# A change to a kernel

A Trainium2 kernel in Tile for eight cores. Each change is traced through the code before it is run; then its result is given, and at the end why.

## The inputs

From the reference program:

~~~python
kernel_name = 'mk_xattn_seq_d1_seqx_r4_088bf2'
~~~

The reference program's inputs, by name, type and shape, before any split over the cores:

~~~text
x: bfloat16 [8, 112, 320]
ctx_2048: bfloat16 [8, 375, 512]
fside_S_0: bfloat16 [112]
L0_xattn_W_q: bfloat16 [320, 320]
L0_xattn_W_k: bfloat16 [512, 320]
L0_xattn_W_v: bfloat16 [512, 320]
L0_xattn_W_k_ip: bfloat16 [512, 320]
L0_xattn_W_v_ip: bfloat16 [512, 320]
L0_xattn_W_out: bfloat16 [320, 320]
L0_xattn_b_out: bfloat16 [320]
~~~

## The kernel

This version passes the check below.

~~~python
import numpy as np
import ml_dtypes
from concourse import mybir
from concourse.libnrt import PhysicalAddress, get_dma_mask_from_physical, logical_to_physical_core_id
BF = mybir.dt.bfloat16
F32 = mybir.dt.float32
ACT = mybir.ActivationFunctionType
ALU = mybir.AluOpType
AX = mybir.AxisListType
ET = mybir.EngineType
S, C, T, E = 112, 320, 375, 512
H, DH, NT = 20, 16, 4
TX = T - NT
TP = 384
TCH = [(0, 128), (128, 128), (256, 115)]
TROW = [128, 128, 119]
COFF = [0, 128, 192]
CORES = ("core_a", "core_b", "hbm")
BANK = 2048
W4 = 4 * S
QP = W4 + 16
OP = 8 * S + 16
OCH = [(0, 0), (64, 64), (192, 0)]
G1H = 12
LO, HI = 1e-15, 1e15
IPLIM = 40.0
GC = 3 * H + H * NT
def input_shard_spec():
    return {"x": (CORES, None, None), "ctx_2048": (CORES, None, None)}
def _consts():
    m = np.zeros((128, 10), np.float32)
    p = np.arange(128)
    m[:, 0] = 0.25 * ((p // 16) % 2 == 0)
    m[:, 1] = 0.25 * ((p // 16) % 2 == 1)
    m[p, 2 + p // 16] = 1.0
    return m
def kernel(tc, ins, outs):
    nc = tc.nc
    x, ctx, fs = ins["x"], ins["ctx_2048"], ins["fside_S_0"]
    wq, wk, wv = ins["L0_xattn_W_q"], ins["L0_xattn_W_k"], ins["L0_xattn_W_v"]
    wki, wvi, wo, bo = (ins["L0_xattn_W_k_ip"], ins["L0_xattn_W_v_ip"],
                        ins["L0_xattn_W_out"], ins["L0_xattn_b_out"])
    out = outs[0]
    cst_d = nc.inline_tensor(_consts().astype(ml_dtypes.bfloat16), name="cst")
    V, A, P, M = nc.vector, nc.scalar, nc.gpsimd, nc.tensor
    with tc.sbuf_pool(name="sb", bufs=1) as sb, tc.psum_pool(name="ps", bufs=1) as ps:
        def st(shape, dt, name):
            return sb.tile(shape, dt, name=name)
        cnt = [0]
        def pt(bank, shape, dt=F32):
            cnt[0] += 1
            return ps.tile(shape, dt, name=f"ps{cnt[0]}", tag=f"ps{cnt[0]}", offset=bank * BANK)
        cst = st([128, 10], BF, "cst_s")
        hm = st([128, 2], F32, "hm")
        ident = st([128, 128], BF, "ident")
        cx = st([128, 3, E], BF, "cx")
        xs = st([S, C], BF, "xs")
        wqs = st([128, 3, C], BF, "wqs")
        wos = st([128, 3, C], BF, "wos")
        wks = st([128, 4, C], BF, "wks")
        wvs = st([128, 4, C], BF, "wvs")
        wkis = st([128, 4, C], BF, "wkis")
        wvis = st([128, 4, C], BF, "wvis")
        fss = st([S, 1], BF, "fss")
        bos = st([1, C], BF, "bos")
        warm = st([128, 512], BF, "warm")
        tiny = st([128, 1], F32, "tiny")
        textT = st([128, 4, TP], BF, "textT")
        xT = st([128, 3, S], BF, "xT")
        qB = st([128, 2, 3, S], BF, "qB")
        kT = st([128, 3, TP], BF, "kT")
        G = st([128, 3, TX], BF, "G")
        VA = st([128, 3, H, DH + 1 + NT], BF, "VA")
        ones = st([128, 128], BF, "ones")
        eall = st([128, 3, 3, OP], BF, "eall")
        pall = st([128, 5, 3, QP], BF, "pall")
        kB = st([128, 3, 32], BF, "kB")
        vB = st([128, 3, 80], BF, "vB")
        ipn = st([128, NT], F32, "ipn")
        ipr = st([128, NT], F32, "ipr")
        ipp = st([128, 2, 3, NT], F32, "ipp")
        tip = st([128, 3, NT], F32, "tip")
        gm = st([S, GC], BF, "gm")
        cl = st([S, H, 4], F32, "cl")
        bad = st([1, 1], mybir.dt.int32, "bad")
        ipsq = st([128, 4, NT], BF, "ipsq")
        cm = st([128, H], F32, "cm")
        ipa = st([S, H, NT], F32, "ipa")
        vw = [st([128, C], BF, f"vw{g}") for g in range(2)]
        txt = st([S, H, DH], BF, "txt")
        pip = [st([S, 128], BF, f"pip{g}") for g in range(2)]
        fsf = st([S, 1], F32, "fsf")
        txtT = st([128, 3, S], BF, "txtT")
        pipT = [st([128, S], BF, f"pipT{g}") for g in range(2)]
        mine = st([S, C], BF, "mine")
        r4 = lambda w: w[:, :].rearrange("(c p) f -> p c f", p=128)
        for i, q in ((0, nc.sync), (1, nc.scalar), (2, nc.sync)):
            n = TROW[i]
            q.dma_start(out=cx[0:n, i, :], in_=ctx[0, i * 128:i * 128 + n, :])
        nc.scalar.dma_start(out=wks[:], in_=r4(wk))
        nc.sync.dma_start(out=xs[:], in_=x[0])
        nc.sync.dma_start(out=cst[:], in_=cst_d[:, :])
        nc.sync.dma_start(out=wqs[:, 0:2, :], in_=wq[0:256, :].rearrange("(c p) f -> p c f", p=128))
        nc.sync.dma_start(out=wqs[64:128, 2, :], in_=wq[256:320, :])
        nc.sync.dma_start(out=wvs[:], in_=r4(wv))
        nc.sync.dma_start(out=wkis[:], in_=r4(wki))
        nc.sync.dma_start(out=wvis[:], in_=r4(wvi))
        nc.sync.dma_start(out=wos[:, 0, :], in_=wo[0:128, :])
        nc.sync.dma_start(out=wos[64:128, 1, :], in_=wo[128:192, :])
        nc.sync.dma_start(out=wos[:, 2, :], in_=wo[192:320, :])
        nc.sync.dma_start(out=fss[:], in_=fs[:].unsqueeze(1))
        nc.sync.dma_start(out=bos[:], in_=bo[:].unsqueeze(0))
        V.memset(warm[:], 0.0)
        V.memset(tiny[:], 1.0)
        P.memset(ident[:], 1.0)
        P.affine_select(ident[:], ident[:], pattern=[[-1, 128]], compare_op=ALU.is_equal, fill=0.0,
                        base=0, channel_multiplier=1)
        P.memset(textT[:, :, T:TP], 0.0)
        P.memset(wqs[0:64, 2, :], 0.0)
        P.memset(ones[:], 1.0)
        P.memset(cm[:], -0.5)
        P.tensor_copy(hm[:], cst[:, 0:2])
        P.memset(VA[:, :, :, DH:DH + 1], 1.0)
        P.memset(eall[:, 0:2, :, 8 * S:], 0.0)
        P.memset(eall[:, 2, :, W4:W4 + 16], 0.0)
        P.memset(vB[:], 0.0)
        P.memset(pall[:, :, :, W4:], 0.0)
        P.memset(wos[0:64, 1, :], 0.0)
        P.memset(pip[0][:], 0.0)
        P.memset(pip[1][:], 0.0)
        P.memset(vw[0][:], 0.0)
        P.memset(vw[1][:], 0.0)
        with tc.manual_schedule(engines={ET.PE, ET.Activation, ET.DVE}):
            A.preload_act_table_set("natural_log_exp_and_others")
            A.activation(tiny[:], tiny[:], ACT.Exp)
            wp = pt(7, [128, 512])
            for _ in range(5):
                M.matmul(wp[:], lhsT=warm[:, 0:128], rhs=warm[:], start=True, stop=True)
            for i in range(3):
                n = TROW[i]
                p = pt(i, [128, 4, 128], BF)
                for c in range(4):
                    M.transpose(p[:, c, 0:n], cx[0:n, i, c * 128:(c + 1) * 128], ident[0:n, 0:n])
                (A.copy if i == 1 else V.tensor_copy)(textT[:, :, i * 128:i * 128 + n], p[:, :, 0:n])
            M.matmul(wp[:], lhsT=warm[:, 0:128], rhs=warm[:], start=True, stop=True)
            def kt(j, b):
                p = pt(b, [128, TP])
                for c in range(4):
                    M.matmul(p[:], lhsT=wks[:, c, COFF[j]:COFF[j] + 128], rhs=textT[:, c, :], start=c == 0, stop=c == 3)
                A.copy(kT[:, j, :], p[:])
            def gram(i, b):
                o, n = TCH[i]
                p = pt(b, [128, T - o])
                for c in range(4):
                    M.matmul(p[0:n, :], lhsT=textT[:, c, o:o + n], rhs=textT[:, c, o:T], start=c == 0, stop=c == 3)
                V.tensor_copy(G[0:n, i, o:o + n], p[0:n, 0:n])
                V.tensor_copy(tip[0:n, i, :], p[0:n, TX - o:])
                if i < 2:
                    A.mul(G[0:n, i, o + n:TX], p[0:n, n:TX - o], 2.0)
            def ipnorm():
                n2p = pt(7, [128, NT])
                for c in range(4):
                    M.matmul(n2p[:], lhsT=ones[:], rhs=ipsq[:, c, :], start=c == 0, stop=c == 3)
                V.tensor_scalar(ipn[:], n2p[:], 1e-24, 4.0, ALU.max, ALU.mult)
                P.tensor_tensor(ipr[:], ipn[:], cm[:, 0:NT], ALU.pow)
            def rnd(o, i):
                r0 = 2 if o == 2 else 0
                nr = 4 - r0
                p = pt(r0, [128, nr, 512])
                for r in range(r0, 4):
                    M.matmul(p[:, r - r0, 0:2 * S].rearrange("p (e s) -> p e s", e=2), lhsT=kT[32 * r:32 * r + 32, o, i * 128:i * 128 + 128],
                             rhs=qB[32 * r:32 * r + 32, :, o, :], start=True, stop=True)
                n = TCH[i][1]
                A.activation(eall[0:n, o, i, 0:nr * 2 * S].rearrange("p (r f) -> p r f", r=nr), p[0:n, :, 0:2 * S], ACT.Exp)
            def vproj(i, b):
                o, n = TCH[i]
                p = pt(b, [128, C])
                for c in range(4):
                    M.matmul(p[0:n, :], lhsT=textT[:, c, o:o + n], rhs=wvs[:, c, :], start=c == 0, stop=c == 3)
                V.tensor_copy(VA[0:n, i, :, 0:DH], p[0:n, :].rearrange("p (h d) -> p h d", h=H))
                P.tensor_tensor(VA[0:n, i, :, DH + 1:], tip[0:n, i, :].unsqueeze(1).broadcast_to([n, H, NT]),
                                ipr[0:n, :].unsqueeze(1).broadcast_to([n, H, NT]), ALU.mult)
            def eT(q, i, n):
                b = (q % 2) * W4
                return eall[0:n, q // 2, i, b:b + W4]
            def y(q, jj):
                oj, nj = TCH[jj]
                p = pt(4 + jj, [128, W4])
                for i in range(jj + 1):
                    n = TCH[i][1]
                    M.matmul(p[0:nj, :], lhsT=G[0:n, i, oj:oj + nj], rhs=eT(q, i, n), start=i == 0, stop=i == jj)
                V.tensor_tensor(pall[0:nj, q, jj, 0:W4], eT(q, jj, nj), p[0:nj, :], ALU.mult)
            def av(q, a, a0):
                for h in range(4):
                    b = (q % 2) * W4 + h * S
                    for i in range(3):
                        n = TCH[i][1]
                        M.matmul(a[:, a0 + h, 0:21], lhsT=eall[0:n, q // 2, i, b:b + 128], rhs=VA[0:n, i, 4 * q + h, :], start=i == 0, stop=i == 2)
            def nn(q, a, a0, ii=(0, 1, 2)):
                for h in range(4):
                    for i in ii:
                        n = TCH[i][1]
                        M.matmul(a[:, a0 + h, 21:22], lhsT=pall[0:n, q, i, h * S:h * S + 128], rhs=ones[0:n, 0:1], start=i == 0, stop=i == 2)
            def ipproj():
                p = pt(7, [128, 2, 3, NT])
                for g, w in ((0, wkis), (1, wvis)):
                    for j in range(3):
                        o = OCH[j][0] if g else COFF[j]
                        for c in range(4):
                            M.matmul(p[:, g, j, :], lhsT=w[:, c, o:o + 128], rhs=textT[:, c, TX:T], start=c == 0, stop=c == 3)
                V.tensor_copy(ipp[:], p[:])
                for j in range(3):
                    for g in range(2):
                        lo = OCH[j][1] if g else 0
                        nh = (128 - lo) // 16
                        c0 = 4 * (OCH[j][0] + lo) // 16
                        d = vB[lo:128, j, c0:c0 + nh * NT] if g else kB[:, j, :]
                        h0 = 2 + lo // 16
                        P.tensor_tensor(
                            d.rearrange("p (h m) -> p h m", m=NT),
                            ipp[lo:128, g, j, :].unsqueeze(1).broadcast_to([128 - lo, nh, NT]),
                            cst[lo:128, h0:h0 + nh].unsqueeze(2).broadcast_to([128 - lo, nh, NT]), ALU.mult)
            def ipscore():
                p = pt(7, [S, H * NT])
                for j in range(3):
                    k0 = 16 if j == 2 else 0
                    for e in range(2):
                        M.matmul(p[:, 32 * j:32 * j + 32 - k0], lhsT=qB[:, e, j, :], rhs=kB[:, j, k0:], start=e == 0, stop=e == 1)
                V.tensor_copy(ipa[:].rearrange("p h m -> p (h m)"), p[:])
                V.tensor_scalar(cl[:], ipa[:], -IPLIM, IPLIM, ALU.max, ALU.min)
                V.tensor_tensor(gm[:, 3 * H:].rearrange("p (h m) -> p h m", m=NT), cl[:], ipa[:], ALU.is_equal)
            def vwmm(g, b):
                h0, nh = (0, G1H) if g == 0 else (G1H, H - G1H)
                p = pt(b, [128, C])
                for j in range(3):
                    M.matmul(p[0:nh * NT, :], lhsT=vB[:, j, h0 * NT:(h0 + nh) * NT], rhs=wos[:, j, :], start=j == 0, stop=j == 2)
                A.copy(vw[g][0:nh * NT, :], p[0:nh * NT, :])
            class Grp:
                def __init__(self, g, h0, nh, a, tag=""):
                    self.g, self.h0, self.nh, self.a = g, h0, nh, a
                    t = lambda name, shape: st(shape, F32, f"{name}{g}{tag}")
                    self.D, self.D2, self.L, self.y, self.dn = (t(k, [S, nh]) for k in ("D", "D2", "L", "y", "dn"))
                    self.cl = t("cl", [S, nh, 2])
                    self.sm = t("sm", [S, nh, NT])
                def bc(self, v):
                    return v.unsqueeze(2).broadcast_to([S, self.nh, NT])
                def dd(self):
                    V.tensor_copy(self.D[:], self.a[0:S, :, DH])
                def rd(self):
                    V.reciprocal(self.dn[:], self.D[:])
                    V.scalar_tensor_tensor(self.D2[:], self.D[:], 1e-24, self.D[:], ALU.mult, ALU.mult)
                def text(self):
                    V.tensor_tensor(txt[:, self.h0:self.h0 + self.nh, :], self.a[0:S, :, 0:DH],
                                    self.dn[:].unsqueeze(2).broadcast_to([S, self.nh, DH]), ALU.mult)
                def rsq(self, h0, nh):
                    A.activation(self.L[:, h0:h0 + nh], self.a[0:S, h0:h0 + nh, 21], ACT.Ln)
                    A.activation(self.y[:, h0:h0 + nh], self.L[:, h0:h0 + nh], ACT.Exp, scale=-0.5)
                def good(self):
                    v = self.a[0:S, :, DH:22:21 - DH]
                    g = gm[:, 3 * self.h0:3 * (self.h0 + self.nh)].rearrange("p (h k) -> p h k", k=3)
                    V.tensor_scalar(self.cl[:], v, LO, HI, ALU.max, ALU.min)
                    V.tensor_tensor(g[:, :, 0:2], self.cl[:], v, ALU.is_equal)
                    V.tensor_tensor(g[:, :, 2], self.cl[:, :, 1], self.D2[:], ALU.is_ge)
                def sem(self):
                    V.tensor_tensor(self.sm[:], self.a[0:S, :, 17:21], self.bc(self.y[:]), ALU.mult)
                def add(self):
                    V.tensor_tensor(self.sm[:], self.sm[:], ipa[:, self.h0:self.h0 + self.nh, :], ALU.add)
                    A.activation(self.sm[:], self.sm[:], ACT.Exp)
                def tot(self):
                    V.tensor_reduce(self.dn[:], self.sm[:], AX.X, ALU.add)
                def inv(self):
                    V.reciprocal(self.dn[:], self.dn[:])
                def prob(self):
                    V.scalar_tensor_tensor(pip[self.g][:, 0:self.nh * NT].rearrange("p (h m) -> p h m", m=NT),
                                           self.sm[:], fsf[:, 0:1], self.bc(self.dn[:]), ALU.mult, ALU.mult)
            tf = txt[:].rearrange("p h d -> p (h d)")
            def res(po):
                for k in range(2):
                    f = slice(160 * k, 160 * k + 160)
                    M.matmul(po[k][:], lhsT=ident[0:S, 0:S], rhs=xs[:, f], start=True, stop=False)
                    M.matmul(po[k][:], lhsT=ones[0:1, 0:S], rhs=bos[:, f], start=False, stop=False)
            def acc(po, l, r, stop=False):
                for k in range(2):
                    M.matmul(po[k][:], lhsT=l, rhs=r[:, 160 * k:160 * k + 160], start=False, stop=stop)
            def outT(b, src, dst, eng):
                p = pt(b, [128, len(src), S], BF)
                for j, t in enumerate(src):
                    M.transpose(p[:, j, :], t, ident[0:S, 0:S])
                for j, t in enumerate(dst):
                    eng(t, p[:, j, :])
            V.tensor_tensor(ipsq[:], textT[:, :, TX:T], textT[:, :, TX:T], ALU.mult)
            kt(0, 4)
            p = pt(3, [128, 3, S], BF)
            for j in range(3):
                M.transpose(p[:, j, :], xs[:, COFF[j]:COFF[j] + 128], ident[0:S, 0:S])
            V.tensor_copy(xT[:], p[:])
            gram(2, 5)
            q0 = pt(7, [128, S])
            q1 = pt(6, [128, 2, S])
            for j in range(3):
                for k in range(3):
                    M.matmul(q1[:, j - 1, :] if j else q0[:], lhsT=wqs[:, k, COFF[j]:COFF[j] + 128], rhs=xT[:, k, :],
                             start=k == 0, stop=k == 2)
            for e in range(2):
                V.tensor_scalar(qB[:, e, 0, :], q0[:], hm[:, e:e + 1], None, ALU.mult)
            gram(0, 4)
            rnd(0, 0)
            for e in range(2):
                A.activation(qB[:, e, 1:3, :], q1[:], ACT.Copy, scale=hm[:, e:e + 1])
            gram(1, 7)
            kt(1, 5)
            rnd(0, 1)
            kt(2, 6)
            ipnorm()
            vproj(0, 4)
            rnd(0, 2)
            vproj(1, 5)
            vproj(2, 6)
            rnd(1, 0)
            y(0, 0), y(0, 1)
            ipproj()
            rnd(1, 1)
            y(0, 2)
            y(1, 0)
            rnd(1, 2)
            y(1, 1)
            ipscore()
            rnd(2, 0)
            y(1, 2)
            a1 = pt(7, [128, G1H, 22])
            av(0, a1, 0)
            nn(0, a1, 0)
            rnd(2, 1)
            y(2, 0), y(2, 1)
            rnd(2, 2)
            av(1, a1, 4)
            nn(1, a1, 4)
            y(2, 2)
            a2 = pt(0, [128, H - G1H, 22])
            av(3, a2, 0)
            y(3, 0), y(3, 1)
            av(2, a1, 8)
            nn(2, a1, 8)
            g1 = Grp(0, 0, G1H, a1)
            g2 = Grp(1, G1H, H - G1H, a2)
            g1.rsq(0, G1H)
            y(3, 2)
            g1.dd()
            g1.rd()
            g1.text()
            av(4, a2, 4)
            y(4, 0)
            g1.sem()
            g1.add()
            y(4, 1)
            nn(3, a2, 0)
            g2.rsq(0, 4)
            g1.tot()
            g1.inv()
            y(4, 2)
            vwmm(0, 1)
            V.tensor_copy(fsf[:], fss[:])
            g1.prob()
            g1.good()
            g2.dd()
            po = [pt(2 + k, [S, 160]) for k in range(2)]
            res(po)
            nn(4, a2, 4)
            g2.rsq(4, 4)
            vwmm(1, 1)
            outT(4, [tf[:, 0:128], pip[0][:]], [txtT[:, 0, :], pipT[0][:]], A.copy)
            g2.sem()
            g2.rd()
            g2.add()
            g2.text()
            outT(5, [tf[:, 64:192], tf[:, 192:320]], [txtT[:, 1, :], txtT[:, 2, :]], A.copy)
            g2.good()
            acc(po, txtT[:, 0, :], wos[:, 0, :])
            acc(po, pipT[0][:], vw[0][:])
            g2.tot()
            g2.inv()
            fp = pt(6, [1, GC])
            M.matmul(fp[:], lhsT=ones[0:S, 0:1], rhs=gm[:], start=True, stop=True)
            for j in (1, 2):
                acc(po, txtT[:, j, :], wos[:, j, :])
            g2.prob()
            with nc.allow_low_precision(reason="small integer counts"):
                V.tensor_reduce(bad[:], fp[:], AX.X, ALU.add)
            outT(7, [pip[1][:]], [pipT[1][:]], V.tensor_copy)
            acc(po, pipT[1][:], vw[1][:], stop=True)
            A.copy(mine[:, 0:160], po[0][:])
            V.tensor_copy(mine[:, 160:320], po[1][:])
        every = st([S, 7, C], BF, "every")
        P.memset(every[:], 0.0)
        nc.scalar.dma_start(out=out[0], in_=mine[:])
        with tc.collective(replica_groups=[list(range(8))], shared_outs=[every[:]], sems=1) as cc:
            (recv,) = cc.sems
            for arm in tc.SwitchCoreId([ET.Pool]):
                me, node = arm.logical % 8, arm.node_id_4
                phys = [logical_to_physical_core_id(arm.logical - me + r, node) for r in range(8)]
                mask = [get_dma_mask_from_physical(f, phys[0]) for f in phys]
                if me:
                    root = PhysicalAddress.from_phys(phys[0], node_id=node)
                    cc.remote_dma(every[:, me - 1, :], mine[:], remote_sem=recv, pid=root.pnc, routing_id=root.rid,
                                  dma_engine_mask=mask[me])
                else:
                    cc.wait_entry_barrier(synchronizes=[every[:]])
                    cc.wait_inc(recv, sum(m.bit_count() for m in mask[1:]), acquire=[every[:]])
        nc.sync.dma_start(out=out[1:8].rearrange("b s c -> s b c"), in_=every[:])
~~~

## The check

Each version is built for the chip and then run in the instruction-level simulator with its race detector on. The run must end, and the outputs must be finite and agree with the reference within bounds. A version can fail by a data race, a semaphore race, a deadlock, NaN or inf, wrong values, a read of memory that it has not written, or a refusal by the build. The simulator fills memory that was never written with NaN and refuses most reads of bytes that still belong to an earlier tile. Tile gives a tile its slot at its first write; tiles of one tag take their slots in the order in which the code first writes them, while other ready work may be reordered; a deadlock over slots is found when the kernel is built.

## Change 1, to the kernel above

~~~diff
--- before.py
+++ after.py
@@ -21,7 +21,7 @@
 QP = W4 + 16
 OP = 8 * S + 16
 OCH = [(0, 0), (64, 64), (192, 0)]
-G1H = 12
+G1H = 8
 LO, HI = 1e-15, 1e15
 IPLIM = 40.0
 GC = 3 * H + H * NT
@@ -69,7 +69,7 @@
         xT = st([128, 3, S], BF, "xT")
         qB = st([128, 2, 3, S], BF, "qB")
         kT = st([128, 3, TP], BF, "kT")
-        G = st([128, 3, TX], BF, "G")
+        G = st([128, 3, T], BF, "G")
         VA = st([128, 3, H, DH + 1 + NT], BF, "VA")
         ones = st([128, 128], BF, "ones")
         eall = st([128, 3, 3, OP], BF, "eall")
@@ -79,7 +79,7 @@
         ipn = st([128, NT], F32, "ipn")
         ipr = st([128, NT], F32, "ipr")
         ipp = st([128, 2, 3, NT], F32, "ipp")
-        tip = st([128, 3, NT], F32, "tip")
+        gw = [st([128, T - i * 128], BF, f"gw{i}") for i in range(2)]
         gm = st([S, GC], BF, "gm")
         cl = st([S, H, 4], F32, "cl")
         bad = st([1, 1], mybir.dt.int32, "bad")
@@ -116,6 +116,10 @@
         P.affine_select(ident[:], ident[:], pattern=[[-1, 128]], compare_op=ALU.is_equal, fill=0.0,
                         base=0, channel_multiplier=1)
         P.memset(textT[:, :, T:TP], 0.0)
+        for i in range(2):
+            P.memset(gw[i][:, 0:128], 1.0)
+            P.memset(gw[i][:, 128:TX - i * 128], 2.0)
+            P.memset(gw[i][:, TX - i * 128:], 1.0)
         P.memset(wqs[0:64, 2, :], 0.0)
         P.memset(ones[:], 1.0)
         P.memset(cm[:], -0.5)
@@ -143,42 +147,54 @@
                     M.transpose(p[:, c, 0:n], cx[0:n, i, c * 128:(c + 1) * 128], ident[0:n, 0:n])
                 (A.copy if i == 1 else V.tensor_copy)(textT[:, :, i * 128:i * 128 + n], p[:, :, 0:n])
             M.matmul(wp[:], lhsT=warm[:, 0:128], rhs=warm[:], start=True, stop=True)
+            def cols(w, c, j):
+                if j < 2:
+                    return w[:, c, 128 * j:128 * j + 128]
+                return w[:, c, 256:320].unsqueeze(1).broadcast_to([128, 2, 64])
             def kt(j, b):
                 p = pt(b, [128, TP])
                 for c in range(4):
-                    M.matmul(p[:], lhsT=wks[:, c, COFF[j]:COFF[j] + 128], rhs=textT[:, c, :], start=c == 0, stop=c == 3)
-                A.copy(kT[:, j, :], p[:])
+                    M.matmul(p[:], lhsT=cols(wks, c, j), rhs=textT[:, c, :], start=c == 0, stop=c == 3)
+                (V.tensor_copy if j else A.copy)(kT[:, j, :], p[:])
             def gram(i, b):
                 o, n = TCH[i]
                 p = pt(b, [128, T - o])
                 for c in range(4):
                     M.matmul(p[0:n, :], lhsT=textT[:, c, o:o + n], rhs=textT[:, c, o:T], start=c == 0, stop=c == 3)
-                V.tensor_copy(G[0:n, i, o:o + n], p[0:n, 0:n])
-                V.tensor_copy(tip[0:n, i, :], p[0:n, TX - o:])
                 if i < 2:
-                    A.mul(G[0:n, i, o + n:TX], p[0:n, n:TX - o], 2.0)
+                    V.tensor_tensor(G[0:n, i, o:], p[0:n, :], gw[i][0:n, :], ALU.mult)
+                else:
+                    V.tensor_copy(G[0:n, i, o:], p[0:n, :])
             def ipnorm():
-                n2p = pt(7, [128, NT])
+                n2p = pt(2, [128, NT])
                 for c in range(4):
                     M.matmul(n2p[:], lhsT=ones[:], rhs=ipsq[:, c, :], start=c == 0, stop=c == 3)
                 V.tensor_scalar(ipn[:], n2p[:], 1e-24, 4.0, ALU.max, ALU.mult)
                 P.tensor_tensor(ipr[:], ipn[:], cm[:, 0:NT], ALU.pow)
             def rnd(o, i):
-                r0 = 2 if o == 2 else 0
-                nr = 4 - r0
-                p = pt(r0, [128, nr, 512])
-                for r in range(r0, 4):
-                    M.matmul(p[:, r - r0, 0:2 * S].rearrange("p (e s) -> p e s", e=2), lhsT=kT[32 * r:32 * r + 32, o, i * 128:i * 128 + 128],
+                tt = [0, 0, 1, 1] if (o, i) == (2, 0) else [i] * 4
+                p = pt(0, [128, 4, 512])
+                rr = range(2, 4) if (o, i) == (2, 2) else range(4)
+                for r in rr:
+                    M.matmul(p[:, r, 0:2 * S].rearrange("p (e s) -> p e s", e=2),
+                             lhsT=kT[32 * r:32 * r + 32, o, tt[r] * 128:tt[r] * 128 + 128],
                              rhs=qB[32 * r:32 * r + 32, :, o, :], start=True, stop=True)
                 n = TCH[i][1]
-                A.activation(eall[0:n, o, i, 0:nr * 2 * S].rearrange("p (r f) -> p r f", r=nr), p[0:n, :, 0:2 * S], ACT.Exp)
+                if o < 2:
+                    d = eall[0:n, o, i, 0:8 * S].rearrange("p (r f) -> p r f", r=4)
+                elif i == 0:
+                    d = eall[0:n, o, 0:2, 0:W4].rearrange("p i (r f) -> p i r f", r=2)
+                else:
+                    d = eall[0:n, o, i, 0:W4].rearrange("p (r f) -> p r f", r=2)
+                v = p[0:n, rr[0]:, 0:2 * S]
+                A.activation(d, v.rearrange("p (i r) f -> p i r f", i=2) if (o, i) == (2, 0) else v, ACT.Exp)
             def vproj(i, b):
                 o, n = TCH[i]
                 p = pt(b, [128, C])
                 for c in range(4):
                     M.matmul(p[0:n, :], lhsT=textT[:, c, o:o + n], rhs=wvs[:, c, :], start=c == 0, stop=c == 3)
                 V.tensor_copy(VA[0:n, i, :, 0:DH], p[0:n, :].rearrange("p (h d) -> p h d", h=H))
-                P.tensor_tensor(VA[0:n, i, :, DH + 1:], tip[0:n, i, :].unsqueeze(1).broadcast_to([n, H, NT]),
+                P.tensor_tensor(VA[0:n, i, :, DH + 1:], G[0:n, i, TX:].unsqueeze(1).broadcast_to([n, H, NT]),
                                 ipr[0:n, :].unsqueeze(1).broadcast_to([n, H, NT]), ALU.mult)
             def eT(q, i, n):
                 b = (q % 2) * W4
@@ -295,84 +311,82 @@
                 M.transpose(p[:, j, :], xs[:, COFF[j]:COFF[j] + 128], ident[0:S, 0:S])
             V.tensor_copy(xT[:], p[:])
             gram(2, 5)
+            ipnorm()
             q0 = pt(7, [128, S])
             q1 = pt(6, [128, 2, S])
             for j in range(3):
                 for k in range(3):
-                    M.matmul(q1[:, j - 1, :] if j else q0[:], lhsT=wqs[:, k, COFF[j]:COFF[j] + 128], rhs=xT[:, k, :],
+                    M.matmul(q1[:, j - 1, :] if j else q0[:], lhsT=cols(wqs, k, j), rhs=xT[:, k, :],
                              start=k == 0, stop=k == 2)
             for e in range(2):
                 V.tensor_scalar(qB[:, e, 0, :], q0[:], hm[:, e:e + 1], None, ALU.mult)
+            for e in range(2):
+                A.activation(qB[:, e, 1:3, :], q1[:], ACT.Copy, scale=hm[:, e:e + 1])
             gram(0, 4)
             rnd(0, 0)
-            for e in range(2):
-                A.activation(qB[:, e, 1:3, :], q1[:], ACT.Copy, scale=hm[:, e:e + 1])
             gram(1, 7)
             kt(1, 5)
             rnd(0, 1)
+            vproj(0, 4)
             kt(2, 6)
-            ipnorm()
-            vproj(0, 4)
             rnd(0, 2)
-            vproj(1, 5)
-            vproj(2, 6)
+            vproj(1, 7)
+            vproj(2, 5)
             rnd(1, 0)
-            y(0, 0), y(0, 1)
+            y(0, 0), y(0, 2)
+            rnd(1, 1)
             ipproj()
-            rnd(1, 1)
-            y(0, 2)
-            y(1, 0)
+            y(0, 1)
             rnd(1, 2)
-            y(1, 1)
+            y(1, 0), y(1, 2)
             ipscore()
             rnd(2, 0)
-            y(1, 2)
+            y(1, 1)
             a1 = pt(7, [128, G1H, 22])
             av(0, a1, 0)
             nn(0, a1, 0)
-            rnd(2, 1)
+            rnd(2, 2)
             y(2, 0), y(2, 1)
-            rnd(2, 2)
             av(1, a1, 4)
             nn(1, a1, 4)
+            g1 = Grp(0, 0, G1H, a1)
+            g1.rsq(0, G1H)
+            a2 = pt(0, [128, H - G1H, 22])
+            g2 = Grp(1, G1H, H - G1H, a2)
             y(2, 2)
-            a2 = pt(0, [128, H - G1H, 22])
-            av(3, a2, 0)
-            y(3, 0), y(3, 1)
-            av(2, a1, 8)
-            nn(2, a1, 8)
-            g1 = Grp(0, 0, G1H, a1)
-            g2 = Grp(1, G1H, H - G1H, a2)
-            g1.rsq(0, G1H)
-            y(3, 2)
             g1.dd()
             g1.rd()
+            av(2, a2, 0)
+            y(3, 0), y(3, 1)
+            nn(2, a2, 0)
             g1.text()
-            av(4, a2, 4)
-            y(4, 0)
             g1.sem()
             g1.add()
-            y(4, 1)
-            nn(3, a2, 0)
-            g2.rsq(0, 4)
+            y(3, 2)
+            av(3, a2, 4)
+            av(4, a2, 8)
+            y(4, 0)
+            nn(3, a2, 4)
             g1.tot()
             g1.inv()
+            y(4, 1)
+            g2.rsq(0, 8)
+            g2.dd()
             y(4, 2)
             vwmm(0, 1)
+            vwmm(1, 2)
+            nn(4, a2, 8)
             V.tensor_copy(fsf[:], fss[:])
             g1.prob()
+            g2.rsq(8, 4)
+            po = [pt(k, [S, 160]) for k in (1, 3)]
+            res(po)
+            g2.rd()
+            g2.sem()
+            g2.text()
+            g2.add()
             g1.good()
-            g2.dd()
-            po = [pt(2 + k, [S, 160]) for k in range(2)]
-            res(po)
-            nn(4, a2, 4)
-            g2.rsq(4, 4)
-            vwmm(1, 1)
             outT(4, [tf[:, 0:128], pip[0][:]], [txtT[:, 0, :], pipT[0][:]], A.copy)
-            g2.sem()
-            g2.rd()
-            g2.add()
-            g2.text()
             outT(5, [tf[:, 64:192], tf[:, 192:320]], [txtT[:, 1, :], txtT[:, 2, :]], A.copy)
             g2.good()
             acc(po, txtT[:, 0, :], wos[:, 0, :])
~~~

### Trace

1. Hunks in order.
- `G1H` 12 → 8, so group 0 holds heads 0–7 and group 1 heads 8–19.
- `G` widens from TX=371 to T=375 columns. `tip` goes; bf16 `gw0` [128,375] and `gw1` [128,247] come, filled by Pool memsets.
- `cols()` gives a broadcast `lhsT` for j=2 in `kt` and in the q projection. `kt` copies on V for j>0.
- `gram` makes one V write of `G`. `ipnorm` goes from bank 7 to bank 2. `rnd` always takes banks 0–3; (2,0) carries two text chunks and (2,2) writes banks 2–3 only.
- `vproj` reads `G[..., TX:]`. The schedule is reordered: `vproj` banks are 4, 7, 5; `a1` [128,8,22] is in bank 7, `a2` [128,12,22] in bank 0, `vwmm` in 1 and 2, `po` in 1 and 3.

2. Do the `gw` shapes and weights match? For i=0, `p` has 375 columns, `G[0:128,0,0:]` has 375 and `gw0` 375: ones at 0–127, twos at 128–370, ones at 371–374. For i=1, all are 247: ones at 0–127, twos at 128–242, ones at 243–246. For i=2, `V.tensor_copy` moves 115 rows × 119 columns. Diagonal, doubled off-diagonal and text-by-ip columns equal the old `G` plus `tip`. The three memsets cover every `gw` column, and the operands are one PSUM and one SBUF tensor, legal on VectorE.

3. `tip` was fp32 and `G[..., TX:]` is bf16. Is that a value fault? The product with `ipr` was already rounded to bf16 in `VA`; the change adds one more rounding, about 2^-9 relative, in a cosine. That is small beside the other bf16 roundings. On Pool, mixed bf16 and fp32 inputs already occur in the `ipp` × `cst` product.

4. What does chunk 2 hold now? `cols` returns columns 256:320 twice, so rows 0–63 and rows 64–127 of `kT[:,2]` and `qB[:,:,2]` both hold heads 16–19. Contraction in the q projection is still over `wqs` rows, with `wqs[0:64,2]` zeroed, so `xT` chunk 2's overlapping rows add nothing.
`ipscore` still contracts all 128 rows for j=2, with `kB[:,2,16:]`. Do the changed rows 0–63 leak in? Columns 16–31 of `kB` are mask heads 4–7, which `cst` makes nonzero only on rows 64–127. The lower rows meet zeros.

5. `rnd(2,0)`: r=0,1 use rows 0–63 with text columns 0–127; r=2,3 use rows 64–127 with text columns 128–255. `hm` depends on (p//16)%2, so r=0 yields heads 16 and 17, r=1 heads 18 and 19, and r=2,3 the same heads. The view "p (i r) f" with i=2 maps r=0,1 to i=0 and r=2,3 to i=1; destination `eall[0:128,2,0:2,0:448]` has the shape [128,2,2,224]. Both sides have a partition dim and three free dims.
`rnd(2,2)` uses text columns 256–383 (`kT` has 384), writes banks 2 and 3, and reads `p[0:115, 2:, 0:224]`, just those. Every `eall[:,2,i]` is thus filled without `rnd(2,1)`; columns 448–463 come from the memset. Each row tile writes its own bank, so the row-tile collision rule stated by the Trainium skill's PSUM page is kept.

6. Is the broadcast `lhsT` legal? It is [128,2,64] with a step of 0: the partition comes from dim 0 and there are 128 weights, against a 128-partition output. An access pattern with element steps in later dims can carry it. The skill's TensorE page ties fast weight load to a column step in a range and does not speak of a repeated outer dim; no printed line refuses it. This stays a residual risk.

7. Bank reuse, walked in code order.
- Bank 2: transpose tile, then `n2p`, read by V before `rnd(0,0)` takes 0–3.
- Bank 7: `wp`, `q0` (read by V), `gram(1)`, `vproj(1)`, `ipproj`, `ipscore`, `a1`, then the last `outT`. The last `a1` reads are in `g1.good`, ahead of `outT(7)`.
- Bank 5: `gram(2)`, `kt(1)`, `vproj(2)`, `y(·,1)`, `outT(5)`.
- Bank 6: `q1` (now read by A before `gram(0)`), `kt(2)`, `y(·,2)`, `fp`.
- Bank 4: `kt(0)`, `gram(0)`, `vproj(0)`, `y(·,0)`, `outT(4)`.
- Banks 0–3: the rounds end with `rnd(2,2)`, whose Exp precedes `a2`, `vwmm` and `po`. `vwmm(0,1)` is copied by A before `res(po)` writes bank 1.
Each old tile's last reader stands in the code before the new tile's first writer, so the fixed PE, ACT and DVE orders form no cycle.

8. Producers before consumers after the moves.
- `ipnorm` needs `ipsq`, emitted before `kt(0)`. `ipr` and `G` precede `vproj`.
- `y(0,2)` follows `rnd(0,2)`; `y(1,0)` uses `eall[:,0]`, complete by then. `y(2,0)` follows `rnd(1,2)`.
- `nn(1)` follows `y(1,0)`, `y(1,2)`, `y(1,1)`. `nn(2)` follows `y(2,2)`, `nn(3)` follows `y(3,2)`, `nn(4)` follows `y(4,2)`.
- `g1.rsq(0,8)` follows `nn(0)` and `nn(1)`, which fill all eight heads of `a1`.
- `g2.rsq(0,8)` follows `nn(2)` and `nn(3)`; `g2.dd` follows `av(4)`; `g2.rsq(8,4)` follows `nn(4)` and precedes `g2.sem`.
- `g2.text` reads `dn` before `g2.tot` overwrites it, both on V. `outT(4)` reads heads 0–7, all from `g1.text`; `outT(5)` reads heads 4–19, after `g2.text`.

9. Does a `start` clear an open group? In `a1` and `a2` every (head, column range) group of three matmuls ends before the next starts, so a cleared bit hurts no partial sum. `po` groups stay open in banks 1 and 3, and after `res(po)` nothing but `acc` writes those banks.

10. Group sizes: `vw[0]` gets 32 rows from `vB` columns 0–31, `vw[1]` 48 rows from 32–79. `pip[0]` has 32 live columns and `pip[1]` 48, the rest zeroed by memset, as are the other `vw` rows. `gm` columns: 0–23, 24–59 and 60–139, equal to GC=140. `a2` is 12·22·4 = 1056 bytes, within one bank. The SBUF growth is about 1.2 KiB; the tail and collective are untouched.

11. No fault was found. The riskiest new access is the repeated-column `lhsT` together with the split `rnd(2,0)`; `hm`'s 32-row period and the "p (i r) f" view close its values, while the operand form is open only to an unseen builder check. The forecast is a pass.

Verdict before the run: it passes the check (chance of passing: 83 in 100).

### Result

The version was refused by the build.

~~~text
AssertionError: matmul: the stationary operand (lhsT) lowers to [[960, 128], [0, 2], [1, 64]], which must be a [K, M] pattern with exactly one free dimension (got 3 dims including the partition dim); slice or rearrange lhsT so its free dims merge (the compiler back end: "RHS AP can only have one free dimension")
~~~

## Trying a fix

Step 6 left this operand open; the build refuses it. The row step 960 is 3 × 320, so this is `wqs` at j=2; `wks`, with rows of 1280, would meet the same refusal in `kt(2, 6)`. The dims [0, 2] and [1, 64] cannot merge, so the repair stores the repeated 64 columns side by side.

~~~diff
--- before.py
+++ after.py
@@ -56,7 +56,7 @@
         cx = st([128, 3, E], BF, "cx")
         xs = st([S, C], BF, "xs")
-        wqs = st([128, 3, C], BF, "wqs")
+        wqs = st([128, 3, 384], BF, "wqs")
         wos = st([128, 3, C], BF, "wos")
-        wks = st([128, 4, C], BF, "wks")
+        wks = st([128, 4, 384], BF, "wks")
         wvs = st([128, 4, C], BF, "wvs")
         wkis = st([128, 4, C], BF, "wkis")
@@ -98,9 +98,9 @@
             n = TROW[i]
             q.dma_start(out=cx[0:n, i, :], in_=ctx[0, i * 128:i * 128 + n, :])
-        nc.scalar.dma_start(out=wks[:], in_=r4(wk))
+        nc.scalar.dma_start(out=wks[:, :, 0:C], in_=r4(wk))
         nc.sync.dma_start(out=xs[:], in_=x[0])
         nc.sync.dma_start(out=cst[:], in_=cst_d[:, :])
-        nc.sync.dma_start(out=wqs[:, 0:2, :], in_=wq[0:256, :].rearrange("(c p) f -> p c f", p=128))
-        nc.sync.dma_start(out=wqs[64:128, 2, :], in_=wq[256:320, :])
+        nc.sync.dma_start(out=wqs[:, 0:2, 0:C], in_=wq[0:256, :].rearrange("(c p) f -> p c f", p=128))
+        nc.sync.dma_start(out=wqs[64:128, 2, 0:C], in_=wq[256:320, :])
         nc.sync.dma_start(out=wvs[:], in_=r4(wv))
         nc.sync.dma_start(out=wkis[:], in_=r4(wki))
@@ -135,4 +135,6 @@
         P.memset(vw[0][:], 0.0)
         P.memset(vw[1][:], 0.0)
+        P.tensor_copy(wqs[:, :, C:384], wqs[:, :, 256:C])
+        P.tensor_copy(wks[:, :, C:384], wks[:, :, 256:C])
         with tc.manual_schedule(engines={ET.PE, ET.Activation, ET.DVE}):
             A.preload_act_table_set("natural_log_exp_and_others")
@@ -149,7 +151,5 @@
             M.matmul(wp[:], lhsT=warm[:, 0:128], rhs=warm[:], start=True, stop=True)
             def cols(w, c, j):
-                if j < 2:
-                    return w[:, c, 128 * j:128 * j + 128]
-                return w[:, c, 256:320].unsqueeze(1).broadcast_to([128, 2, 64])
+                return w[:, c, 128 * j:128 * j + 128]
             def kt(j, b):
                 p = pt(b, [128, TP])
~~~

Every `cols` slice is now 128 adjacent columns, one free dim, and columns 320–383 repeat 256–319, so both halves of chunk 2 still hold heads 16–19. The two Pool copies wait for the loads and the memset of `wqs`, all earlier in the code. The tiles grow by 896 bytes per partition. A second refusal hidden by this one, perhaps at the four-dimensional Exp of `rnd(2, 0)`, is the main risk left. Chance of passing: 86 in 100.

The patched version passed the check.

The patched version passes, though it was not run on a chip. The patch cures the fault: `cols` hands the matmul one contiguous run, and chunk 2 keeps heads 16–19 in both halves. It gives up 896 bytes per partition, and the j=2 projections now wait for a Pool copy. DMAs into columns 320–383 could supply the repeat instead. The two Pool copies were tested only together with the rest.

## Why change 1 failed

The deciding rule comes from the build's message: the stationary operand is a [K, M] pattern, one partition dim and one free dim. A zero-step repeat in front of a unit-step run stays a dim of its own. Before the change, `kt` and the q projection sliced `COFF[j]:COFF[j] + 128`, 128 adjacent columns for each j, so their operands always had one free dim.

On a chip. The build refuses this version, so no program exists and nothing reaches a chip.

The trace in hindsight. Step 6 asked the right question about `broadcast_to([128, 2, 64])`, then answered that an access pattern "with element steps in later dims can carry it". That holds for operands in general and was assumed for the stationary operand without a check that the free dims merge. The step left a residual risk, and the verdict still put a pass at 83.

The printed code showed the warning: every `lhsT` in the passing kernel is a plain two-dimensional slice, while among matmul operands multi-dimensional views appear only on `rhs` and on outputs, as in `rhs=qB[32 * r:32 * r + 32, :, o, :]`. The new operand was the only one of its form.

The patched version keeps the text split of `rnd(2,0)`, so the pass bears out step 5 and the values in step 4.

To carry over. When a change gives a matmul without a DoubleRow `perf_mode` a new `lhsT` view, lower it to [step, count] pairs by hand: after the partition pair, the free dims must merge into one; a step-0 repeat in front of a run of several columns does not merge.
